# A change to a kernel

A Trainium2 kernel in Tile for eight cores. Each change is traced through the code before it is run; then its result is given, and at the end why.

## The inputs

From the reference program:

~~~python
kernel_name = 'mk_adj_resnorm_d2_adj_r2_ae2b60'
_drawn_inputs = setup_float32
def setup_float32(seed: int=0):
    np.random.seed(seed)
    _w = jnp.asarray
    def _rec_inputs():
        import jax
        import jax.numpy as jnp
        _gk = jax.random.key(0)
        x = -0.000929 + 1 * jax.random.normal(jax.random.fold_in(_gk, 1), (4096, 128), jnp.float32)
        _a = jax.random.bernoulli(jax.random.fold_in(_gk, 2), 0.00390625, (4096, 4096))
        _a = jnp.logical_or(_a, jnp.eye(4096, dtype=bool))
        _af = _a.astype(jnp.float32)
        _af = _af * jax.random.uniform(jax.random.fold_in(_gk, 3), (4096, 4096), jnp.float32, 0.05, 1)
        adj = _af
        return (x, adj)
    x, adj = _rec_inputs()
    def _L0_gnn_setup():
        import jax, jax.numpy as jnp
        import numpy as np
        N = 4096
        H = 128
        key = jax.random.key(0)
        k_x, k_A, k_W = jax.random.split(key, 3)
        x = jax.random.normal(k_x, (N, H), dtype=jnp.float32)
        A = jax.random.uniform(k_A, (N, N), dtype=jnp.float32)
        alpha = jnp.array([0.5], dtype=jnp.float32)
        bound = 1.0 / np.sqrt(H)
        W = jax.random.uniform(k_W, (H, H), dtype=jnp.float32, minval=-bound, maxval=bound)
        b = jnp.zeros((H,), dtype=jnp.float32)
        t = jnp.zeros((1,), dtype=jnp.float32)
        return {'t': t, 'x': x, 'A': A, 'alpha': alpha, 'W': W, 'b': b}
    _L0_gnn_all = _L0_gnn_setup()
    _L0_gnn_in = {k: v for k, v in _L0_gnn_all.items() if k in ('t', 'alpha', 'W', 'b')}
    del _L0_gnn_all
    def _L1_gnn_setup():
        import jax, jax.numpy as jnp
        import numpy as np
        K = 5
        TAU = 0.5
        N = 4096
        IN_DIM = 128
        OUT_DIM = 128
        def _cheb_coeff(k_order: int, tau: float) -> jnp.ndarray:
            ks = jnp.arange(k_order, dtype=jnp.float32)
            x_k = jnp.cos(jnp.pi * (ks + 0.5) / k_order)
            return 2.0 / k_order * jnp.exp(-tau * x_k)
        key = jax.random.key(0)
        k1, k2, k3 = jax.random.split(key, 3)
        x = jax.random.normal(k1, (N, IN_DIM), dtype=jnp.float32)
        laplacian = jax.random.normal(k2, (N, N), dtype=jnp.float32) / np.sqrt(N)
        limit = np.sqrt(6.0 / (IN_DIM + OUT_DIM))
        theta = jax.random.uniform(k3, (K, IN_DIM, OUT_DIM), dtype=jnp.float32, minval=-limit, maxval=limit)
        return {'x': x, 'laplacian': laplacian, 'theta': theta}
    _L1_gnn_all = _L1_gnn_setup()
    _L1_gnn_in = {k: v for k, v in _L1_gnn_all.items() if k in ('theta',)}
    del _L1_gnn_all
    return {'x': x, 'adj': adj, 'L0_gnn_t': _L0_gnn_in['t'], 'L0_gnn_alpha': _L0_gnn_in['alpha'], 'L0_gnn_W': _L0_gnn_in['W'], 'L0_gnn_b': _L0_gnn_in['b'], 'L1_gnn_theta': _L1_gnn_in['theta']}
def setup_float32(seed=0):
    import zlib
    import numpy as np
    out = dict(_drawn_inputs(seed))
    spreads = {'L0_gnn_b': (0.0, 0.1)}
    factors = {}
    for name, (base, spread) in spreads.items():
        noise = np.random.default_rng([zlib.crc32(name.encode()), seed]).standard_normal(out[name].shape)
        drawn = base * np.exp(spread * noise) if base else spread * noise
        out[name] = jnp.asarray(drawn.astype(out[name].dtype))
    for name, factor in factors.items():
        out[name] = (out[name] * factor).astype(out[name].dtype)
    return out
def setup_inputs():
    return {k: jnp.asarray(v).astype(jnp.bfloat16) for k, v in setup_float32(0).items()}
~~~

## The kernel

This version passes the check below.

~~~python
import math
from concourse import bass
from concourse import mybir
NC = 8
P = 128
D = 128
N = 4096
RPC = N // NC
IB = RPC // P
NCH = N // P
K = 5
TAU = 0.5
EPS = 1e-5
BF = mybir.dt.bfloat16
F32 = mybir.dt.float32
ALU = mybir.AluOpType
ACT = mybir.ActivationFunctionType
ENG = mybir.EngineType
def input_shard_spec():
    rows = (("core_a", "core_b", "hbm"), None)
    return {"adj": rows}
def _coeffs():
    return [2.0 / K * math.exp(-TAU * math.cos(math.pi * (k + 0.5) / K)) for k in range(K)]
def kernel(tc, ins, outs):
    nc = tc.nc
    x, adj = ins["x"], ins["adj"]
    W, bvec, alpha, theta = ins["L0_gnn_W"], ins["L0_gnn_b"], ins["L0_gnn_alpha"], ins["L1_gnn_theta"]
    out = outs[0]
    ck = _coeffs()
    LCH = 16
    with (
        tc.sbuf_pool(name="big", bufs=1) as big,
        tc.sbuf_pool(name="sm", bufs=1) as sm,
        tc.sbuf_pool(name="wk", bufs=4) as wk,
        tc.psum_pool(name="tps", bufs=4) as tps,
        tc.psum_pool(name="aps", bufs=1) as aps,
        tc.manual_schedule(engines={ENG.PE, ENG.DVE, ENG.Activation, ENG.Pool}),
    ):
        NR = NC // 2
        A = [[big.tile([P, 2 * RPC], BF, name=f"A{i}_{R}") for R in range(NR)] for i in range(IB)]
        AT = [[big.tile([P, 2, IB, P], BF, name=f"AT{i}_{R}") for R in range(NR)] for i in range(IB)]
        XS = [big.tile([P, 2, 2, 256], BF, name=f"XS{R}") for R in range(NR)]
        WX = D + 2
        xall = [big.tile([P, 2, IB, WX], BF, name=f"xall{R}") for R in range(NR)]
        x_sb = sm.tile([P, IB, D], BF, name="x_sb")
        w_sb = sm.tile([P, D], BF, name="w_sb")
        b_sb = sm.tile([P, D], BF, name="b_sb")
        a_sb = sm.tile([P, 1], BF, name="a_sb")
        th4_sb = sm.tile([P, D], BF, name="th4_sb")
        th_sb = sm.tile([P, K - 1, D], BF, name="th_sb")
        adj_v = adj[:, :].rearrange("(h p q) n -> h q p n", h=2, q=2)
        ident = sm.tile([P, P], BF, name="ident")
        warm = sm.tile([P, 512], BF, name="warm")
        eps_t = sm.tile([P, 1], F32, name="eps_t")
        sq = sm.tile([P, 1], F32, name="sq")
        nc.gpsimd.memset(ident[:], 0.0)
        nc.gpsimd.affine_select(
            out=ident[:], in_=ident[:], compare_op=ALU.not_equal, fill=1.0, base=0, pattern=[[-1, P]], channel_multiplier=1
        )
        nc.vector.memset(warm[:], 0.0)
        nc.vector.memset(eps_t[:], EPS)
        for R in range(NR):
            nc.vector.memset(xall[R][:, :, :, D:], 1.0)
        nc.scalar.dma_start(out=w_sb[:], in_=W[:, :])
        nc.scalar.dma_start(out=a_sb[:], in_=alpha[:].partition_broadcast(P))
        nc.scalar.activation(out=sq[:], in_=eps_t[:], func=ACT.Sqrt, bias=eps_t[:, 0:1])
        pid = nc.gpsimd.partition_id()
        nc.gpsimd.dma_start(
            out=x_sb[:].rearrange("p (h q) d -> p h (q d)", h=2),
            in_=x[bass.ds(pid * RPC, RPC), :].rearrange("(h p q) d -> p h (q d)", h=2, q=2),
        )
        def load_a(i, R, c0=0, c1=2 * RPC):
            nc.sync.dma_start(out=A[i][R][:, c0:c1], in_=adj_v[i // 2, i % 2, :, R * 2 * RPC + c0 : R * 2 * RPC + c1])
        def load_x(R):
            nc.sync.dma_start(
                out=XS[R][:],
                in_=x[R * 2 * RPC : (R + 1) * 2 * RPC, :].rearrange("(r h p q) d -> p r h (q d)", r=2, h=2, q=2),
            )
        load_a(0, 0, 0, RPC)
        load_a(0, 0, RPC, 2 * RPC)
        load_x(0)
        load_a(1, 0)
        load_a(0, 1)
        load_x(1)
        load_a(1, 1)
        load_a(2, 0)
        load_a(0, 2)
        load_x(2)
        load_a(1, 2)
        load_a(0, 3)
        load_x(3)
        load_a(1, 3)
        nc.sync.dma_start(out=b_sb[:], in_=bvec[:].partition_broadcast(P))
        load_a(2, 1)
        nc.sync.dma_start(out=th4_sb[:], in_=theta[K - 1, :, :])
        for i, R in [(2, 2), (2, 3), (3, 0), (3, 1), (3, 2), (3, 3)]:
            load_a(i, R)
        nc.sync.dma_start(out=th_sb[:], in_=theta[: K - 1, :, :].rearrange("k d o -> d k o"))
        wps = tps.tile([P, 512], F32, name="tp", tag="tp")
        def filler(n):
            for _ in range(n):
                nc.tensor.matmul(out=wps[:], lhsT=warm[:, :P], rhs=warm[:], start=True, stop=True)
        filler(6)
        a_f = sm.tile([P, 1], F32, name="a_f")
        oma = sm.tile([P, 1], F32, name="oma")
        xo = sm.tile([P, IB, D], F32, name="xo")
        eall = [big.tile([P, IB, NC, D], BF, name=f"eall{s}") for s in range(4)]
        yall = [big.tile([P, NC, 2, D], BF, name=f"yall{h}") for h in range(2)]
        ths = sm.tile([P, K, D], BF, name="ths")
        wT = sm.tile([P, D], BF, name="wT")
        x1b = sm.tile([P, IB, D], BF, name="x1b")
        x1T = sm.tile([P, RPC], BF, name="x1T")
        e = [sm.tile([P, IB, D], BF, name=f"e{s}") for s in range(4)]
        yb = sm.tile([P, IB, D], BF, name="yb")
        out_v = out[:, :].rearrange("(r h p q) d -> h p r q d", r=NC, h=2, q=2)
        with tc.collective(
            replica_groups=[list(range(NC))],
            shared_outs=[t[:] for t in yall + eall],
            sems=16 + 4,
        ) as cc:
            sem = cc.sems
            acc = [aps.tile([P, 512], F32, name=f"acc{i}", tag=f"acc{i}") for i in range(IB)]
            def T(i, R, eng):
                tp = tps.tile([P, 2, IB, P], BF, name="tp", tag="tp")
                for rr in range(2):
                    for g in range(IB):
                        c0 = rr * RPC + (g // 2) * 256 + g % 2
                        nc.tensor.transpose(out=tp[:, rr, g, :], in_=A[i][R][:, c0 : c0 + 255 : 2], identity=ident[:])
                if eng == "v":
                    nc.vector.tensor_copy(out=AT[i][R][:], in_=tp[:])
                else:
                    nc.scalar.copy(out=AT[i][R][:], in_=tp[:])
            def put_x(R, eng):
                e_ = nc.vector if eng == "v" else nc.gpsimd
                e_.tensor_copy(out=xall[R][:, :, :, :D], in_=XS[R][:].rearrange("p r h (q d) -> p r (h q) d", q=2))
            def w_transpose():
                tp = tps.tile([P, 1024], BF, name="tp", tag="tp")
                nc.tensor.transpose(out=tp[:, :P], in_=w_sb[:], identity=ident[:])
                nc.scalar.copy(out=wT[:], in_=tp[:, :P])
            def m0(i, R):
                for rr in range(2):
                    for g in range(IB):
                        nc.tensor.matmul(
                            out=acc[i][:, :WX], lhsT=AT[i][R][:, rr, g, :], rhs=xall[R][:, rr, g, :],
                            start=(R == 0 and rr == 0 and g == 0), stop=(R == NR - 1 and rr == 1 and g == IB - 1),
                        )
            def ln_stats(z):
                st = wk.tile([P, 6], F32, name="st", tag="st")
                mv = wk.tile([P, 2], F32, name="mv", tag="mv")
                rs = wk.tile([P, 1], F32, name="rs", tag="rs")
                nc.vector.bn_stats(out=st[:], in_=z)
                nc.vector.bn_aggr(out=mv[:], in_=st[:])
                nc.scalar.activation(out=rs[:], in_=mv[:, 1:2], func=ACT.Sqrt, bias=eps_t[:, 0:1])
                return mv, rs
            def ln_apply(z, dst, mv, rs):
                nc.vector.reciprocal(out=rs[:], in_=rs[:])
                nc.vector.tensor_scalar(out=dst, in0=z, scalar1=mv[:, 0:1], scalar2=rs[:, 0:1], op0=ALU.subtract, op1=ALU.mult)
            t0 = {}
            def tail0_a(i):
                ab = wk.tile([P, D], BF, name="ab", tag="ab")
                dgt = wk.tile([P, 1], F32, name="dgt", tag="dgt")
                inv = wk.tile([P, 1], F32, name="inv", tag="inv")
                nc.vector.scalar_tensor_tensor(
                    out=ab[:], in0=acc[i][:, :D], scalar=a_f[:, 0:1], in1=xo[:, i, :], op0=ALU.mult, op1=ALU.add
                )
                dg = dgt[:]
                nc.vector.tensor_scalar(
                    out=dg, in0=acc[i][:, D : D + 1], scalar1=a_f[:, 0:1], scalar2=oma[:, 0:1], op0=ALU.mult, op1=ALU.add
                )
                nc.vector.scalar_tensor_tensor(out=inv[:], in0=dg, scalar=0.0, in1=dg, op0=ALU.is_equal, op1=ALU.add)
                nc.vector.reciprocal(out=inv[:], in_=inv[:])
                nc.vector.scalar_tensor_tensor(out=inv[:], in0=dg, scalar=0.0, in1=inv[:], op0=ALU.not_equal, op1=ALU.mult)
                t0[i] = [ab, inv]
            def tail0_t(i):
                tp = tps.tile([P, 1024], BF, name="tp", tag="tp")
                nc.tensor.transpose(out=tp[:, :P], in_=t0[i][0][:], identity=ident[:])
                abT = wk.tile([P, D], BF, name="abT", tag="abT")
                nc.scalar.copy(out=abT[:], in_=tp[:, :P])
                t0[i].append(abT)
            def tail0_w(i):
                ab, inv, abT = t0[i]
                ps = tps.tile([P, 512], F32, name="tp", tag="tp")
                nc.tensor.matmul(out=ps[:, :D], lhsT=abT[:], rhs=wT[:], start=True, stop=True)
                u = wk.tile([P, D], F32, name="u", tag="u")
                z = wk.tile([P, D], F32, name="z", tag="z")
                nc.vector.scalar_tensor_tensor(out=u[:], in0=ps[:, :D], scalar=inv[:, 0:1], in1=b_sb[:], op0=ALU.mult, op1=ALU.add)
                nc.vector.scalar_tensor_tensor(out=z[:], in0=u[:], scalar=0.0, in1=x_sb[:, i, :], op0=ALU.max, op1=ALU.add)
                t0[i] = (z, *ln_stats(z[:]))
            def tail0_n(i):
                z, mv, rs = t0[i]
                ln_apply(z[:], x1b[:, i, :], mv, rs)
            def tx(i):
                tp = tps.tile([P, 1024], BF, name="tp", tag="tp")
                nc.tensor.transpose(out=tp[:, :P], in_=x1b[:, i, :], identity=ident[:])
                nc.scalar.copy(out=x1T[:, i * P : (i + 1) * P], in_=tp[:, :P])
            def send(s, i):
                inc = cc.remote_dma_broadcast_einops(
                    eall[s][:, i, :, :], e[s][:, i, :], remote_sem=sem[s * 4 + i], repeat="R p f -> S p R f"
                )
                cc.wait_inc(sem[s * 4 + i], inc, acquire=[eall[s][:, i, :, :]])
            def e4(i):
                ps = tps.tile([P, 512], F32, name="tp", tag="tp")
                nc.tensor.matmul(out=ps[:, :D], lhsT=x1T[:, i * P : (i + 1) * P], rhs=ths[:, 4, :], start=True, stop=True)
                nc.scalar.copy(out=e[0][:, i, :], in_=ps[:, :D])
                send(0, i)
            stage_acc = {}
            tt = sm.tile([P, IB, D], F32, name="tt")
            def pre_final(i):
                nc.gpsimd.tensor_scalar(out=tt[:, i, :], in0=e[2][:, i, :], scalar1=-0.5, scalar2=None, op0=ALU.mult)
                nc.gpsimd.tensor_tensor(out=tt[:, i, :], in0=tt[:, i, :], in1=x1b[:, i, :], op=ALU.add)
            def acc_mm(s, i, lhsT, rhs, stop):
                start = (s, i) not in stage_acc
                if start:
                    stage_acc[s, i] = aps.tile([P, 512], F32, name=f"acc{i}", tag=f"acc{i}")
                nc.tensor.matmul(out=stage_acc[s, i][:, :D], lhsT=lhsT, rhs=rhs, start=start, stop=stop)
            def base(s, i):
                acc_mm(s, i, x1T[:, i * P : (i + 1) * P], ths[:, 3 - s, :], False)
            def unit(s, i, g, last=False):
                for r in range(NC):
                    acc_mm(s, i, AT[i][r // 2][:, r % 2, g, :], eall[s][:, g, r, :], last and r == NC - 1)
            def fin(s, i):
                a = stage_acc[s, i][:, :D]
                if s == 0:
                    nc.vector.tensor_scalar(out=e[1][:, i, :], in0=a, scalar1=2.0, scalar2=None, op0=ALU.mult)
                elif s == 1:
                    nc.vector.scalar_tensor_tensor(out=e[2][:, i, :], in0=a, scalar=2.0, in1=e[0][:, i, :], op0=ALU.mult, op1=ALU.subtract)
                elif s == 2:
                    nc.vector.scalar_tensor_tensor(out=e[3][:, i, :], in0=e[1][:, i, :], scalar=-0.5, in1=a, op0=ALU.mult, op1=ALU.add)
                if s < 3:
                    send(s + 1, i)
                    return
                z2 = wk.tile([P, D], F32, name="z2", tag="z2")
                nc.vector.tensor_tensor(out=z2[:], in0=tt[:, i, :], in1=a, op=ALU.add)
                ln_apply(z2[:], yb[:, i, :], *ln_stats(z2[:]))
                inc = cc.remote_dma_broadcast_einops(yall[i // 2][:, :, i % 2, :], yb[:, i, :], remote_sem=sem[16 + i], repeat="R p f -> S p R f")
                cc.wait_inc(sem[16 + i], inc, acquire=[yall[i // 2][:, :, i % 2, :]])
                if i % 2 == 1:
                    nc.sync.dma_start(out=out_v[i // 2], in_=yall[i // 2][:])
            def small():
                nc.vector.tensor_copy(out=a_f[:], in_=a_sb[:])
                nc.vector.tensor_scalar(out=oma[:], in0=a_sb[:], scalar1=-1.0, scalar2=1.0, op0=ALU.mult, op1=ALU.add)
            def own_x():
                nc.vector.tensor_scalar(out=xo[:], in0=x_sb[:], scalar1=oma[:, 0:1], scalar2=None, op0=ALU.mult)
            def theta4():
                nc.gpsimd.tensor_scalar(out=ths[:, 4, :], in0=th4_sb[:], scalar1=2.0 * ck[4], scalar2=None, op0=ALU.mult)
            def thetas():
                for k in range(4):
                    nc.gpsimd.tensor_scalar(out=ths[:, k, :], in0=th_sb[:, k, :], scalar1=ck[k], scalar2=None, op0=ALU.mult)
            named = {"small": small, "own": own_x, "th4": theta4, "th": thetas, "W": w_transpose}
            tails = {"a": tail0_a, "t": tail0_t, "w": tail0_w, "n": tail0_n, "x": tx, "e": e4}
            order = """
                T00v W X0v m00 T10s T01v m10 X1v small m01 T11s T20v m11 own T02s m20 X2p T12v m02 T03s m12 X3p T13v
                m03 a0 T21s m13 t0 T22v a1 m21 w0 T23s t1 m22 th4 n0 T30v w1 m23 a2 x0 T31s t2 n1 m30 e0
                T32v x1 w2 m31 e1 T33s m32 n2 u00 x2 m33 a3 e2 u10 t3 u20 u30 w3 u01 th u11 u21 n3 u31 x3 u02 e3 u12 u22 u32
            """
            for o in order.split():
                if o in named:
                    named[o]()
                elif o[0] == "T":
                    T(int(o[1]), int(o[2]), o[3])
                elif o[0] == "X":
                    put_x(int(o[1]), o[2])
                elif o[0] == "m":
                    m0(int(o[1]), int(o[2]))
                elif o[0] == "u":
                    unit(0, int(o[1]), int(o[2]))
                else:
                    tails[o[0]](int(o[1]))
            for i in range(4):
                base(0, i)
            for i in range(4):
                unit(0, i, 3, last=True)
                fin(0, i)
            for s in range(1, 4):
                if s < 3:
                    pre = [(0, 0), (1, 0), (0, 1), (1, 1), (0, 2), (1, 2), (2, 0), (2, 1)]
                    post = [(0, 3), (1, 3), (2, 2), (2, 3), (3, 0), (3, 1), (3, 2), (3, 3)]
                else:
                    pre = [(0, 0), (1, 0), (0, 1), (1, 1), (0, 2), (1, 2), (2, 0)]
                    post = [(0, 3), (1, 3), (2, 1), (2, 2), (2, 3), (3, 0), (3, 1), (3, 2), (3, 3)]
                for i, g in pre:
                    unit(s, i, g)
                for i in range(4):
                    base(s, i)
                if s == 3:
                    for i in range(4):
                        pre_final(i)
                for i, g in post:
                    unit(s, i, g, last=(g == 3))
                    if g == 3:
                        fin(s, i)
~~~

## The check

Each version is built for the chip and then run in the instruction-level simulator with its race detector on. The run must end, and the outputs must be finite and agree with the reference within bounds. A version can fail by a data race, a semaphore race, a deadlock, NaN or inf, wrong values, a read of memory that it has not written, or a refusal by the build. The simulator fills memory that was never written with NaN and refuses most reads of bytes that still belong to an earlier tile. Tile gives a tile its slot at its first write; tiles of one tag take their slots in the order in which the code first writes them, while other ready work may be reordered; a deadlock over slots is found when the kernel is built.

## Change 1, to the kernel above

~~~diff
--- before.py
+++ after.py
@@ -19,6 +19,126 @@
 def input_shard_spec():
     rows = (("core_a", "core_b", "hbm"), None)
     return {"adj": rows}
+NR = NC // 2
+LOADS = "A00a A00b X0 A10 A01 X1 A11 A20 A02 X2 A12 A03 X3 A13 b A21 t4 A22 A23 A30 A31 A32 A33 th".split()
+COST = {"A": 794, "X": 794, "b": 182, "t4": 182, "th": 728}
+def plan(loads=LOADS, first=9866, own_at=15000):
+    arrive, t, idx = {}, first, {}
+    for n, l in enumerate(loads):
+        c = COST.get(l) or COST[l[0]] / (2 if l[-1] in "ab" and len(l) == 4 else 1)
+        t += c
+        if n == 1:
+            t += 240
+        if t > own_at and "own" not in arrive:
+            t += 397
+            arrive["own"] = t + 1600
+        arrive[l.rstrip("ab") if len(l) == 4 else l] = t + 1270
+        idx[l[:3]] = n
+    steps = {}
+    def add(name, eng, dur, deps, prio, alloc=False, frees=None, at=0):
+        engs = dur if isinstance(dur, dict) else {eng: dur}
+        steps[name] = dict(engs=engs, deps=deps, prio=prio, alloc=alloc, frees=frees, at=at)
+    PE_V, V_PE, VV = 190, 170, 130
+    add(("small",), "v", 140, [], -50, at=13500)
+    add(("own",), "v", 396, [(("small",), VV)], -50, at=arrive["own"])
+    add(("W",), "t", 66, [], 3.5, alloc=True, at=12400)
+    add(("Wc",), "s", 158, [(("W",), PE_V)], -60, frees=("W",))
+    add(("th4",), "p", 492, [], -10, at=arrive["t4"])
+    for k in range(K - 1):
+        add(("th", k), "p", 492, [], 50 - k, at=arrive["th"])
+    for R in range(NR):
+        if R < 2:
+            add(("X", R), "v", 335, [], -40, at=arrive[f"X{R}"])
+        else:
+            add(("X", R), "p", 976, [], -40, at=arrive[f"X{R}"])
+    for i in range(IB):
+        for R in range(NR):
+            n = idx[f"A{i}{R}"]
+            add(("T", i, R), "t", 528, [], n - 1.5, alloc=True, at=arrive[f"A{i}{R}"])
+            add(("V", i, R), None, {"v": 598, "s": 904}, [(("T", i, R), PE_V)], n, frees=("T", i, R))
+            deps = [(("V", i, R), V_PE), (("X", R), V_PE)]
+            if R:
+                deps.append((("m", i, R - 1), 0))
+            add(("m", i, R), "t", 540, deps, max(n, idx[f"X{R}"]))
+        last = ("m", i, NR - 1)
+        c = -100 + i
+        add(("ab", i), "v", 263, [(last, PE_V), (("own",), VV)], c)
+        add(("dg", i), "v", 186, [(last, PE_V), (("small",), VV), (("ab", i), 0)], c)
+        add(("i1", i), "v", 70, [(("dg", i), VV)], c + 5)
+        add(("i2", i), "v", 75, [(("i1", i), VV)], c + 5)
+        add(("i3", i), "v", 70, [(("i2", i), VV)], c + 5)
+        add(("tt", i), "t", 66, [(("ab", i), V_PE)], c, alloc=True)
+        add(("tc", i), "s", 158, [(("tt", i), PE_V)], c, frees=("tt", i))
+        add(("w", i), "t", 66, [(("tc", i), V_PE), (("Wc",), V_PE)], c, alloc=True)
+        add(("u", i), "v", 263, [(("w", i), PE_V), (("i3", i), VV)], c, frees=("w", i))
+        add(("z", i), "v", 202, [(("u", i), VV)], c)
+        add(("bs", i), "v", 202, [(("z", i), VV)], c)
+        add(("ba", i), "v", 75, [(("bs", i), VV)], c)
+        add(("sq", i), "s", 188, [(("ba", i), VV)], c)
+        add(("rc", i), "v", 75, [(("sq", i), VV)], c)
+        add(("ap", i), "v", 256, [(("rc", i), VV)], c)
+        add(("x1", i), "t", 66, [(("ap", i), V_PE)], c, alloc=True)
+        add(("xc", i), "s", 158, [(("x1", i), PE_V)], c, frees=("x1", i))
+        add(("e4", i), "t", 66, [(("xc", i), V_PE), (("th4",), V_PE)], c, alloc=True)
+        add(("ec", i), "s", 158, [(("e4", i), PE_V)], c, frees=("e4", i))
+        add(("send", 0, i), "p", 150, [(("ec", i), 100)], c)
+    pre = [(0, 0), (1, 0), (0, 1), (1, 1), (0, 2), (1, 2), (2, 0), (2, 1)]
+    post = [(0, 3), (1, 3), (2, 2), (2, 3), (3, 0), (3, 1), (3, 2), (3, 3)]
+    for s in range(4):
+        for i in range(IB):
+            dep = [(("fin", s - 1, i), V_PE)] if s else [(("dg", i), V_PE)]
+            add(("base", s, i), "t", 66, dep + [(("xc", i), V_PE), (("th", 3 - s), V_PE)], 1000 + 100 * s + 10 + i / 10)
+            for g in range(IB):
+                o = (pre + post).index((i, g))
+                if s == 0:
+                    o = g * 4 + i
+                o += 10 if o >= 8 else 0
+                d = [(("send", s, g), 2250)] + ([(("V", i, R), V_PE) for R in range(NR)] if s == 0 else [])
+                add(("unit", s, i, g), "t", 528, dep + d, 1000 + 100 * s + o)
+            parts = [(("unit", s, i, g), PE_V) for g in range(IB)] + [(("base", s, i), PE_V)]
+            c = -200 + i
+            if s < 3:
+                add(("fin", s, i), "v", 263, parts, c)
+                add(("send", s + 1, i), "p", 150, [(("fin", s, i), 100)], c)
+            else:
+                add(("pf", i), "p", 900, [(("fin", 1, i), VV), (("ap", i), VV)], 100 + i, at=0)
+                add(("fin", 3, i), "v", 202, parts + [(("pf", i), VV)], c)
+                add(("fbs", i), "v", 202, [(("fin", 3, i), VV)], c)
+                add(("fba", i), "v", 75, [(("fbs", i), VV)], c)
+                add(("fsq", i), "s", 188, [(("fba", i), VV)], c)
+                add(("frc", i), "v", 75, [(("fsq", i), VV)], c)
+                add(("fap", i), "v", 256, [(("frc", i), VV)], c)
+                add(("fsend", i), "p", 150, [(("fap", i), 100)], c)
+    free = {"t": 11900, "v": 9500, "s": 12000, "p": 9500}
+    started, ended, ring, order = {}, {}, [], []
+    todo = dict(steps)
+    rank = {n: j for j, n in enumerate(steps)}
+    freed_by = {st["frees"]: n for n, st in steps.items() if st["frees"]}
+    while todo:
+        best = None
+        for name, st in todo.items():
+            if any(d not in ended for d, _ in st["deps"]):
+                continue
+            ready = max([st["at"]] + [ended[d] + l for d, l in st["deps"]])
+            if st["alloc"] and len(ring) >= 4:
+                rel = freed_by[ring[-4]]
+                if rel not in ended:
+                    continue
+                ready = max(ready, ended[rel] + 150)
+            for e, dur in st["engs"].items():
+                begin = max(ready, free[e])
+                key = (begin, st["prio"], begin + dur, rank[name])
+                if best is None or key < best[0]:
+                    best = (key, name, e, begin, dur)
+        _, name, e, begin, dur = best
+        started[name], ended[name] = begin, begin + dur
+        free[e] = begin + dur
+        if todo[name]["alloc"]:
+            ring.append(name)
+        order.append((begin, name, e))
+        del todo[name]
+    order.sort(key=lambda o: o[0])
+    return order, ended
 def _coeffs():
     return [2.0 / K * math.exp(-TAU * math.cos(math.pi * (k + 0.5) / K)) for k in range(K)]
 def kernel(tc, ins, outs):
@@ -36,7 +156,6 @@
         tc.psum_pool(name="aps", bufs=1) as aps,
         tc.manual_schedule(engines={ENG.PE, ENG.DVE, ENG.Activation, ENG.Pool}),
     ):
-        NR = NC // 2
         A = [[big.tile([P, 2 * RPC], BF, name=f"A{i}_{R}") for R in range(NR)] for i in range(IB)]
         AT = [[big.tile([P, 2, IB, P], BF, name=f"AT{i}_{R}") for R in range(NR)] for i in range(IB)]
         XS = [big.tile([P, 2, 2, 256], BF, name=f"XS{R}") for R in range(NR)]
@@ -50,14 +169,14 @@
         th_sb = sm.tile([P, K - 1, D], BF, name="th_sb")
         adj_v = adj[:, :].rearrange("(h p q) n -> h q p n", h=2, q=2)
         ident = sm.tile([P, P], BF, name="ident")
-        warm = sm.tile([P, 512], BF, name="warm")
+        warm = sm.tile([P, P], BF, name="warm")
         eps_t = sm.tile([P, 1], F32, name="eps_t")
         sq = sm.tile([P, 1], F32, name="sq")
+        nc.vector.memset(warm[:], 0.0)
         nc.gpsimd.memset(ident[:], 0.0)
         nc.gpsimd.affine_select(
             out=ident[:], in_=ident[:], compare_op=ALU.not_equal, fill=1.0, base=0, pattern=[[-1, P]], channel_multiplier=1
         )
-        nc.vector.memset(warm[:], 0.0)
         nc.vector.memset(eps_t[:], EPS)
         for R in range(NR):
             nc.vector.memset(xall[R][:, :, :, D:], 1.0)
@@ -65,10 +184,6 @@
         nc.scalar.dma_start(out=a_sb[:], in_=alpha[:].partition_broadcast(P))
         nc.scalar.activation(out=sq[:], in_=eps_t[:], func=ACT.Sqrt, bias=eps_t[:, 0:1])
         pid = nc.gpsimd.partition_id()
-        nc.gpsimd.dma_start(
-            out=x_sb[:].rearrange("p (h q) d -> p h (q d)", h=2),
-            in_=x[bass.ds(pid * RPC, RPC), :].rearrange("(h p q) d -> p h (q d)", h=2, q=2),
-        )
         def load_a(i, R, c0=0, c1=2 * RPC):
             nc.sync.dma_start(out=A[i][R][:, c0:c1], in_=adj_v[i // 2, i % 2, :, R * 2 * RPC + c0 : R * 2 * RPC + c1])
         def load_x(R):
@@ -76,31 +191,23 @@
                 out=XS[R][:],
                 in_=x[R * 2 * RPC : (R + 1) * 2 * RPC, :].rearrange("(r h p q) d -> p r h (q d)", r=2, h=2, q=2),
             )
-        load_a(0, 0, 0, RPC)
-        load_a(0, 0, RPC, 2 * RPC)
-        load_x(0)
-        load_a(1, 0)
-        load_a(0, 1)
-        load_x(1)
-        load_a(1, 1)
-        load_a(2, 0)
-        load_a(0, 2)
-        load_x(2)
-        load_a(1, 2)
-        load_a(0, 3)
-        load_x(3)
-        load_a(1, 3)
-        nc.sync.dma_start(out=b_sb[:], in_=bvec[:].partition_broadcast(P))
-        load_a(2, 1)
-        nc.sync.dma_start(out=th4_sb[:], in_=theta[K - 1, :, :])
-        for i, R in [(2, 2), (2, 3), (3, 0), (3, 1), (3, 2), (3, 3)]:
-            load_a(i, R)
-        nc.sync.dma_start(out=th_sb[:], in_=theta[: K - 1, :, :].rearrange("k d o -> d k o"))
+        for l in LOADS:
+            if l[0] == "A":
+                c0, c1 = {"a": (0, RPC), "b": (RPC, 2 * RPC)}.get(l[3:], (0, 2 * RPC))
+                load_a(int(l[1]), int(l[2]), c0, c1)
+            elif l[0] == "X":
+                load_x(int(l[1]))
+            elif l == "b":
+                nc.sync.dma_start(out=b_sb[:], in_=bvec[:].partition_broadcast(P))
+            elif l == "t4":
+                nc.sync.dma_start(out=th4_sb[:], in_=theta[K - 1, :, :])
+            else:
+                nc.sync.dma_start(out=th_sb[:], in_=theta[: K - 1, :, :].rearrange("k d o -> d k o"))
         wps = tps.tile([P, 512], F32, name="tp", tag="tp")
         def filler(n):
             for _ in range(n):
-                nc.tensor.matmul(out=wps[:], lhsT=warm[:, :P], rhs=warm[:], start=True, stop=True)
-        filler(6)
+                nc.tensor.matmul(out=wps[:, :P], lhsT=warm[:], rhs=warm[:], start=True, stop=True)
+        filler(26)
         a_f = sm.tile([P, 1], F32, name="a_f")
         oma = sm.tile([P, 1], F32, name="oma")
         xo = sm.tile([P, IB, D], F32, name="xo")
@@ -120,172 +227,163 @@
         ) as cc:
             sem = cc.sems
             acc = [aps.tile([P, 512], F32, name=f"acc{i}", tag=f"acc{i}") for i in range(IB)]
-            def T(i, R, eng):
-                tp = tps.tile([P, 2, IB, P], BF, name="tp", tag="tp")
+            tmp = {}
+            def ps_bf():
+                return tps.tile([P, 1024], BF, name="tp", tag="tp")
+            def ps_f():
+                return tps.tile([P, 512], F32, name="tp", tag="tp")
+            def work(name, cols, dt=F32):
+                return wk.tile([P, cols], dt, name=name, tag=name)
+            def small(e):
+                nc.vector.tensor_copy(out=a_f[:], in_=a_sb[:])
+                nc.vector.tensor_scalar(out=oma[:], in0=a_sb[:], scalar1=-1.0, scalar2=1.0, op0=ALU.mult, op1=ALU.add)
+            def own(e):
+                nc.vector.tensor_scalar(out=xo[:], in0=x_sb[:], scalar1=oma[:, 0:1], scalar2=None, op0=ALU.mult)
+            def T(e, i, R):
+                tp = tmp["T", i, R] = ps_bf()
                 for rr in range(2):
                     for g in range(IB):
                         c0 = rr * RPC + (g // 2) * 256 + g % 2
-                        nc.tensor.transpose(out=tp[:, rr, g, :], in_=A[i][R][:, c0 : c0 + 255 : 2], identity=ident[:])
-                if eng == "v":
-                    nc.vector.tensor_copy(out=AT[i][R][:], in_=tp[:])
+                        k = rr * IB + g
+                        nc.tensor.transpose(out=tp[:, k * P : (k + 1) * P], in_=A[i][R][:, c0 : c0 + 255 : 2], identity=ident[:])
+            def V(e, i, R):
+                dst, src = AT[i][R][:].rearrange("p r g f -> p (r g f)"), tmp["T", i, R][:]
+                if e == "v":
+                    nc.vector.tensor_copy(out=dst, in_=src)
                 else:
-                    nc.scalar.copy(out=AT[i][R][:], in_=tp[:])
-            def put_x(R, eng):
-                e_ = nc.vector if eng == "v" else nc.gpsimd
-                e_.tensor_copy(out=xall[R][:, :, :, :D], in_=XS[R][:].rearrange("p r h (q d) -> p r (h q) d", q=2))
-            def w_transpose():
-                tp = tps.tile([P, 1024], BF, name="tp", tag="tp")
-                nc.tensor.transpose(out=tp[:, :P], in_=w_sb[:], identity=ident[:])
-                nc.scalar.copy(out=wT[:], in_=tp[:, :P])
-            def m0(i, R):
+                    nc.scalar.copy(out=dst, in_=src)
+            def X(e, R):
+                eng = nc.vector if e == "v" else nc.gpsimd
+                eng.tensor_copy(out=xall[R][:, :, :, :D], in_=XS[R][:].rearrange("p r h (q d) -> p r (h q) d", q=2))
+            def W_(e):
+                tmp["W"] = ps_bf()
+                nc.tensor.transpose(out=tmp["W"][:, :P], in_=w_sb[:], identity=ident[:])
+            def Wc(e):
+                nc.scalar.copy(out=wT[:], in_=tmp["W"][:, :P])
+            def th4(e):
+                nc.gpsimd.tensor_scalar(out=ths[:, 4, :], in0=th4_sb[:], scalar1=2.0 * ck[4], scalar2=None, op0=ALU.mult)
+            def th(e, k):
+                nc.gpsimd.tensor_scalar(out=ths[:, k, :], in0=th_sb[:, k, :], scalar1=ck[k], scalar2=None, op0=ALU.mult)
+            def m(e, i, R):
                 for rr in range(2):
                     for g in range(IB):
                         nc.tensor.matmul(
                             out=acc[i][:, :WX], lhsT=AT[i][R][:, rr, g, :], rhs=xall[R][:, rr, g, :],
                             start=(R == 0 and rr == 0 and g == 0), stop=(R == NR - 1 and rr == 1 and g == IB - 1),
                         )
-            def ln_stats(z):
-                st = wk.tile([P, 6], F32, name="st", tag="st")
-                mv = wk.tile([P, 2], F32, name="mv", tag="mv")
-                rs = wk.tile([P, 1], F32, name="rs", tag="rs")
-                nc.vector.bn_stats(out=st[:], in_=z)
-                nc.vector.bn_aggr(out=mv[:], in_=st[:])
-                nc.scalar.activation(out=rs[:], in_=mv[:, 1:2], func=ACT.Sqrt, bias=eps_t[:, 0:1])
-                return mv, rs
-            def ln_apply(z, dst, mv, rs):
-                nc.vector.reciprocal(out=rs[:], in_=rs[:])
-                nc.vector.tensor_scalar(out=dst, in0=z, scalar1=mv[:, 0:1], scalar2=rs[:, 0:1], op0=ALU.subtract, op1=ALU.mult)
-            t0 = {}
-            def tail0_a(i):
-                ab = wk.tile([P, D], BF, name="ab", tag="ab")
-                dgt = wk.tile([P, 1], F32, name="dgt", tag="dgt")
-                inv = wk.tile([P, 1], F32, name="inv", tag="inv")
+            def ab(e, i):
+                tmp["ab", i] = work("ab", D, BF)
                 nc.vector.scalar_tensor_tensor(
-                    out=ab[:], in0=acc[i][:, :D], scalar=a_f[:, 0:1], in1=xo[:, i, :], op0=ALU.mult, op1=ALU.add
-                )
-                dg = dgt[:]
+                    out=tmp["ab", i][:], in0=acc[i][:, :D], scalar=a_f[:, 0:1], in1=xo[:, i, :], op0=ALU.mult, op1=ALU.add
+                )
+            def dg(e, i):
+                tmp["dg", i], tmp["inv", i] = work("dg", 1), work("inv", 1)
                 nc.vector.tensor_scalar(
-                    out=dg, in0=acc[i][:, D : D + 1], scalar1=a_f[:, 0:1], scalar2=oma[:, 0:1], op0=ALU.mult, op1=ALU.add
-                )
-                nc.vector.scalar_tensor_tensor(out=inv[:], in0=dg, scalar=0.0, in1=dg, op0=ALU.is_equal, op1=ALU.add)
-                nc.vector.reciprocal(out=inv[:], in_=inv[:])
-                nc.vector.scalar_tensor_tensor(out=inv[:], in0=dg, scalar=0.0, in1=inv[:], op0=ALU.not_equal, op1=ALU.mult)
-                t0[i] = [ab, inv]
-            def tail0_t(i):
-                tp = tps.tile([P, 1024], BF, name="tp", tag="tp")
-                nc.tensor.transpose(out=tp[:, :P], in_=t0[i][0][:], identity=ident[:])
-                abT = wk.tile([P, D], BF, name="abT", tag="abT")
-                nc.scalar.copy(out=abT[:], in_=tp[:, :P])
-                t0[i].append(abT)
-            def tail0_w(i):
-                ab, inv, abT = t0[i]
-                ps = tps.tile([P, 512], F32, name="tp", tag="tp")
-                nc.tensor.matmul(out=ps[:, :D], lhsT=abT[:], rhs=wT[:], start=True, stop=True)
-                u = wk.tile([P, D], F32, name="u", tag="u")
-                z = wk.tile([P, D], F32, name="z", tag="z")
-                nc.vector.scalar_tensor_tensor(out=u[:], in0=ps[:, :D], scalar=inv[:, 0:1], in1=b_sb[:], op0=ALU.mult, op1=ALU.add)
-                nc.vector.scalar_tensor_tensor(out=z[:], in0=u[:], scalar=0.0, in1=x_sb[:, i, :], op0=ALU.max, op1=ALU.add)
-                t0[i] = (z, *ln_stats(z[:]))
-            def tail0_n(i):
-                z, mv, rs = t0[i]
-                ln_apply(z[:], x1b[:, i, :], mv, rs)
-            def tx(i):
-                tp = tps.tile([P, 1024], BF, name="tp", tag="tp")
-                nc.tensor.transpose(out=tp[:, :P], in_=x1b[:, i, :], identity=ident[:])
-                nc.scalar.copy(out=x1T[:, i * P : (i + 1) * P], in_=tp[:, :P])
-            def send(s, i):
+                    out=tmp["dg", i][:], in0=acc[i][:, D : D + 1], scalar1=a_f[:, 0:1], scalar2=oma[:, 0:1], op0=ALU.mult, op1=ALU.add
+                )
+            def i1(e, i):
+                d_ = tmp["dg", i][:]
+                nc.vector.scalar_tensor_tensor(out=tmp["inv", i][:], in0=d_, scalar=0.0, in1=d_, op0=ALU.is_equal, op1=ALU.add)
+            def i2(e, i):
+                nc.vector.reciprocal(out=tmp["inv", i][:], in_=tmp["inv", i][:])
+            def i3(e, i):
+                v_ = tmp["inv", i][:]
+                nc.vector.scalar_tensor_tensor(out=v_, in0=tmp["dg", i][:], scalar=0.0, in1=v_, op0=ALU.not_equal, op1=ALU.mult)
+            def tt_(e, i):
+                tmp["abp", i] = ps_bf()
+                nc.tensor.transpose(out=tmp["abp", i][:, :P], in_=tmp["ab", i][:], identity=ident[:])
+            def tc_(e, i):
+                tmp["abT", i] = work("abT", D, BF)
+                nc.scalar.copy(out=tmp["abT", i][:], in_=tmp["abp", i][:, :P])
+            def w(e, i):
+                tmp["wp", i] = ps_f()
+                nc.tensor.matmul(out=tmp["wp", i][:, :D], lhsT=tmp["abT", i][:], rhs=wT[:], start=True, stop=True)
+            def u(e, i):
+                tmp["u", i] = work("u", D)
+                nc.vector.scalar_tensor_tensor(
+                    out=tmp["u", i][:], in0=tmp["wp", i][:, :D], scalar=tmp["inv", i][:, 0:1], in1=b_sb[:], op0=ALU.mult, op1=ALU.add
+                )
+            def z(e, i):
+                tmp["z", i] = work("z", D)
+                nc.vector.scalar_tensor_tensor(out=tmp["z", i][:], in0=tmp["u", i][:], scalar=0.0, in1=x_sb[:, i, :], op0=ALU.max, op1=ALU.add)
+            def bs(e, i, k="z"):
+                tmp["st", i] = work("st", 6)
+                nc.vector.bn_stats(out=tmp["st", i][:], in_=tmp[k, i][:])
+            def ba(e, i):
+                tmp["mv", i], tmp["rs", i] = work("mv", 2), work("rs", 1)
+                nc.vector.bn_aggr(out=tmp["mv", i][:], in_=tmp["st", i][:])
+            def sq_(e, i):
+                nc.scalar.activation(out=tmp["rs", i][:], in_=tmp["mv", i][:, 1:2], func=ACT.Sqrt, bias=eps_t[:, 0:1])
+            def rc(e, i):
+                nc.vector.reciprocal(out=tmp["rs", i][:], in_=tmp["rs", i][:])
+            def ap(e, i, k="z", dst=None):
+                nc.vector.tensor_scalar(
+                    out=(dst or x1b)[:, i, :], in0=tmp[k, i][:], scalar1=tmp["mv", i][:, 0:1], scalar2=tmp["rs", i][:, 0:1],
+                    op0=ALU.subtract, op1=ALU.mult,
+                )
+            def x1(e, i):
+                tmp["xp", i] = ps_bf()
+                nc.tensor.transpose(out=tmp["xp", i][:, :P], in_=x1b[:, i, :], identity=ident[:])
+            def xc(e, i):
+                nc.scalar.copy(out=x1T[:, i * P : (i + 1) * P], in_=tmp["xp", i][:, :P])
+            def e4(e, i):
+                tmp["ep", i] = ps_f()
+                nc.tensor.matmul(out=tmp["ep", i][:, :D], lhsT=x1T[:, i * P : (i + 1) * P], rhs=ths[:, 4, :], start=True, stop=True)
+            def ec(eng, i):
+                nc.scalar.copy(out=e[0][:, i, :], in_=tmp["ep", i][:, :D])
+            def send(eng, s, i):
                 inc = cc.remote_dma_broadcast_einops(
                     eall[s][:, i, :, :], e[s][:, i, :], remote_sem=sem[s * 4 + i], repeat="R p f -> S p R f"
                 )
                 cc.wait_inc(sem[s * 4 + i], inc, acquire=[eall[s][:, i, :, :]])
-            def e4(i):
-                ps = tps.tile([P, 512], F32, name="tp", tag="tp")
-                nc.tensor.matmul(out=ps[:, :D], lhsT=x1T[:, i * P : (i + 1) * P], rhs=ths[:, 4, :], start=True, stop=True)
-                nc.scalar.copy(out=e[0][:, i, :], in_=ps[:, :D])
-                send(0, i)
-            stage_acc = {}
+            group = {}
+            def piece(s, i):
+                if (s, i) not in group:
+                    group[s, i] = [aps.tile([P, 512], F32, name=f"acc{i}", tag=f"acc{i}"), 0]
+                group[s, i][1] += 1
+                return group[s, i][0][:, :D], group[s, i][1] == 1, group[s, i][1] == 5
+            def base(eng, s, i):
+                o, first, last = piece(s, i)
+                nc.tensor.matmul(out=o, lhsT=x1T[:, i * P : (i + 1) * P], rhs=ths[:, 3 - s, :], start=first, stop=last)
+            def unit(eng, s, i, g):
+                o, first, last = piece(s, i)
+                for r in range(NC):
+                    nc.tensor.matmul(
+                        out=o, lhsT=AT[i][r // 2][:, r % 2, g, :], rhs=eall[s][:, g, r, :],
+                        start=first and r == 0, stop=last and r == NC - 1,
+                    )
             tt = sm.tile([P, IB, D], F32, name="tt")
-            def pre_final(i):
+            def pf(eng, i):
                 nc.gpsimd.tensor_scalar(out=tt[:, i, :], in0=e[2][:, i, :], scalar1=-0.5, scalar2=None, op0=ALU.mult)
                 nc.gpsimd.tensor_tensor(out=tt[:, i, :], in0=tt[:, i, :], in1=x1b[:, i, :], op=ALU.add)
-            def acc_mm(s, i, lhsT, rhs, stop):
-                start = (s, i) not in stage_acc
-                if start:
-                    stage_acc[s, i] = aps.tile([P, 512], F32, name=f"acc{i}", tag=f"acc{i}")
-                nc.tensor.matmul(out=stage_acc[s, i][:, :D], lhsT=lhsT, rhs=rhs, start=start, stop=stop)
-            def base(s, i):
-                acc_mm(s, i, x1T[:, i * P : (i + 1) * P], ths[:, 3 - s, :], False)
-            def unit(s, i, g, last=False):
-                for r in range(NC):
-                    acc_mm(s, i, AT[i][r // 2][:, r % 2, g, :], eall[s][:, g, r, :], last and r == NC - 1)
-            def fin(s, i):
-                a = stage_acc[s, i][:, :D]
+            def fin(eng, s, i):
+                a = group[s, i][0][:, :D]
                 if s == 0:
                     nc.vector.tensor_scalar(out=e[1][:, i, :], in0=a, scalar1=2.0, scalar2=None, op0=ALU.mult)
                 elif s == 1:
                     nc.vector.scalar_tensor_tensor(out=e[2][:, i, :], in0=a, scalar=2.0, in1=e[0][:, i, :], op0=ALU.mult, op1=ALU.subtract)
                 elif s == 2:
                     nc.vector.scalar_tensor_tensor(out=e[3][:, i, :], in0=e[1][:, i, :], scalar=-0.5, in1=a, op0=ALU.mult, op1=ALU.add)
-                if s < 3:
-                    send(s + 1, i)
-                    return
-                z2 = wk.tile([P, D], F32, name="z2", tag="z2")
-                nc.vector.tensor_tensor(out=z2[:], in0=tt[:, i, :], in1=a, op=ALU.add)
-                ln_apply(z2[:], yb[:, i, :], *ln_stats(z2[:]))
+                else:
+                    tmp["z2", i] = work("z2", D)
+                    nc.vector.tensor_tensor(out=tmp["z2", i][:], in0=tt[:, i, :], in1=a, op=ALU.add)
+            def fsend(eng, i):
                 inc = cc.remote_dma_broadcast_einops(yall[i // 2][:, :, i % 2, :], yb[:, i, :], remote_sem=sem[16 + i], repeat="R p f -> S p R f")
                 cc.wait_inc(sem[16 + i], inc, acquire=[yall[i // 2][:, :, i % 2, :]])
                 if i % 2 == 1:
                     nc.sync.dma_start(out=out_v[i // 2], in_=yall[i // 2][:])
-            def small():
-                nc.vector.tensor_copy(out=a_f[:], in_=a_sb[:])
-                nc.vector.tensor_scalar(out=oma[:], in0=a_sb[:], scalar1=-1.0, scalar2=1.0, op0=ALU.mult, op1=ALU.add)
-            def own_x():
-                nc.vector.tensor_scalar(out=xo[:], in0=x_sb[:], scalar1=oma[:, 0:1], scalar2=None, op0=ALU.mult)
-            def theta4():
-                nc.gpsimd.tensor_scalar(out=ths[:, 4, :], in0=th4_sb[:], scalar1=2.0 * ck[4], scalar2=None, op0=ALU.mult)
-            def thetas():
-                for k in range(4):
-                    nc.gpsimd.tensor_scalar(out=ths[:, k, :], in0=th_sb[:, k, :], scalar1=ck[k], scalar2=None, op0=ALU.mult)
-            named = {"small": small, "own": own_x, "th4": theta4, "th": thetas, "W": w_transpose}
-            tails = {"a": tail0_a, "t": tail0_t, "w": tail0_w, "n": tail0_n, "x": tx, "e": e4}
-            order = """
-                T00v W X0v m00 T10s T01v m10 X1v small m01 T11s T20v m11 own T02s m20 X2p T12v m02 T03s m12 X3p T13v
-                m03 a0 T21s m13 t0 T22v a1 m21 w0 T23s t1 m22 th4 n0 T30v w1 m23 a2 x0 T31s t2 n1 m30 e0
-                T32v x1 w2 m31 e1 T33s m32 n2 u00 x2 m33 a3 e2 u10 t3 u20 u30 w3 u01 th u11 u21 n3 u31 x3 u02 e3 u12 u22 u32
-            """
-            for o in order.split():
-                if o in named:
-                    named[o]()
-                elif o[0] == "T":
-                    T(int(o[1]), int(o[2]), o[3])
-                elif o[0] == "X":
-                    put_x(int(o[1]), o[2])
-                elif o[0] == "m":
-                    m0(int(o[1]), int(o[2]))
-                elif o[0] == "u":
-                    unit(0, int(o[1]), int(o[2]))
-                else:
-                    tails[o[0]](int(o[1]))
-            for i in range(4):
-                base(0, i)
-            for i in range(4):
-                unit(0, i, 3, last=True)
-                fin(0, i)
-            for s in range(1, 4):
-                if s < 3:
-                    pre = [(0, 0), (1, 0), (0, 1), (1, 1), (0, 2), (1, 2), (2, 0), (2, 1)]
-                    post = [(0, 3), (1, 3), (2, 2), (2, 3), (3, 0), (3, 1), (3, 2), (3, 3)]
-                else:
-                    pre = [(0, 0), (1, 0), (0, 1), (1, 1), (0, 2), (1, 2), (2, 0)]
-                    post = [(0, 3), (1, 3), (2, 1), (2, 2), (2, 3), (3, 0), (3, 1), (3, 2), (3, 3)]
-                for i, g in pre:
-                    unit(s, i, g)
-                for i in range(4):
-                    base(s, i)
-                if s == 3:
-                    for i in range(4):
-                        pre_final(i)
-                for i, g in post:
-                    unit(s, i, g, last=(g == 3))
-                    if g == 3:
-                        fin(s, i)
+            emit = {
+                "small": small, "own": own, "T": T, "V": V, "X": X, "W": W_, "Wc": Wc, "th4": th4, "th": th, "m": m,
+                "ab": ab, "dg": dg, "i1": i1, "i2": i2, "i3": i3, "tt": tt_, "tc": tc_, "w": w, "u": u, "z": z,
+                "bs": bs, "ba": ba, "sq": sq_, "rc": rc, "ap": ap, "x1": x1, "xc": xc, "e4": e4, "ec": ec,
+                "send": send, "base": base, "unit": unit, "pf": pf, "fin": fin, "fsend": fsend,
+                "fbs": lambda eng, i: bs(eng, i, "z2"), "fba": ba, "fsq": sq_, "frc": rc,
+                "fap": lambda eng, i: ap(eng, i, "z2", yb),
+            }
+            for _, (name, *args), eng in plan()[0]:
+                emit[name](eng, *args)
+                if (name, *args) == ("X", 2):
+                    nc.gpsimd.dma_start(
+                        out=x_sb[:].rearrange("p (h q) d -> p h (q d)", h=2),
+                        in_=x[bass.ds(pid * RPC, RPC), :].rearrange("(h p q) d -> p h (q d)", h=2, q=2),
+                    )
~~~

### Trace

**Step 1. Hunks in order.**
- New module-level `NR`, `LOADS`, `COST` and `plan`: pure Python that simulates times and returns step names sorted by begin time.
- `NR` leaves the kernel body.
- `warm` shrinks to `[P, P]`, and its memset moves ahead of the Pool memset.
- The early `nc.gpsimd.dma_start(out=x_sb...)` is removed.
- The Sync loads become a loop over `LOADS`.
- The filler goes from 6 matmuls of 512 columns to 26 of 128.
- The helpers are split into smaller pieces, most of them on one engine, that pass tiles through `tmp` or `group`. PSUM tag `tp` (4 slots), tags `acc0..3` (1 slot each), the `wk` tags (4 slots each) and 20 semaphores stay.
- The hand-written `order` becomes `for _, (name, *args), eng in plan()[0]`, with the `x_sb` load issued right after step `("X", 2)`.

**Step 2. Loads.** `"A00a"` gives `l[3:] == "a"`, columns 0..512; `"A00b"` gives 512..1024; `"A10"` gives `""`, the full 1024. The order A00a, A00b, X0, A10, A01, X1, A11, A20, A02, X2, ... th equals the removed list. `b`, `t4` and `th` fill `b_sb`, `th4_sb` and `th_sb` before any compute piece is emitted. These bytes have writers.

**Step 3. Filler.** `wps[:, :P]` takes `warm[:]` as both operands, 128 x 128, after the memset. Nothing reads `wps`. Its slot frees after the filler. Legal.

**Step 4. Who writes `x_sb` before its readers?** The readers are `own` (`in0=x_sb[:]`) and `z` (`in1=x_sb[:, i, :]`). The only writer is now the `nc.gpsimd.dma_start` under `if (name, *args) == ("X", 2)`. So the place of `("own",)` relative to `("X", 2)` in the plan matters, and `own`'s deps list only `("small",)`. The arrival times by hand, with `first=9866`:
- A00a: t=10263. A00b: 10660+240=10900, arrives 12170.
- X0: t=11694, arrives 12964. A10: 12488, 13758. A01: 13282, 14552.
- X1: 14076, 15346. A11: 14870, 16140.
- A20: 15664 exceeds 15000, so t=16061 and `arrive["own"]` = 17661. A20 arrives 17331.
- A02: 16855, 18125. X2: 17649, arrives 18919.

`("X", 2)` has `at=18919` on "p", so it cannot begin before 18919. `own` may begin from 17661 once "v" is free.

**Step 5. The "v" engine up to that point.**
- T00 on "t" 12170-12698, then W 12698-12764. V00 is ready at 12698+190=12888. Both copy engines are free, and the tie at equal begin goes to the shorter: "v" 12888-13486.
- X0 on "v" 13486-13821. `small` 13821-13961.
- T10 13758-14286, m00 14286-14826, V10 on "v" 14476-15074.
- T01 14826-15354, X1 on "v" 15346-15681. V01 is ready at 15544 with "v" busy, so "s" takes it, 15544-16448.
- T11 16140-16668, V11 on "v" 16858-17456.
- T20 17331-17859, so V20 is not ready before 18049.

"v" is thus free from 17456, and `own` begins at 17661. Even a slip in this hand count cannot reverse the order: `own` has priority -50, below every V or X, so it would wait at most for one straddling 598 step, about 18259, still under 18919.

**Step 6. What that order emits.** `order.sort(key=lambda o: o[0])` places `own` (17661) before `("X", 2)` (18919). The loop therefore emits

`nc.vector.tensor_scalar(out=xo[:], in0=x_sb[:], scalar1=oma[:, 0:1], ...)`

while nothing has written `x_sb`; the `dma_start` into it is emitted later. Could the dependency tracker make `own` wait for that DMA? Dependencies come from the tile access history in trace order, so a write traced afterwards orders itself behind the read, never the reverse. Tile also gives `x_sb` its slot at its first write, so at the read the tile has neither a slot nor data. This is a read of unwritten memory on every core. Had the read been let through, NaN would enter `xo`, then `ab`.

**Step 7. PSUM ring `tp`.** Each allocation waits in the plan for the freer of `ring[-4]`, so that freer ends before the new step begins and is emitted earlier. All allocations lie on "t", whose begins rise. With `wps` one more tile precedes them, used only by the filler. No slot cycle.

**Step 8. Accumulator tags.** `base(0, i)` and `unit(0, i, g)` depend on `dg(i)`, which itself follows `ab(i)`, the last readers of the first `acc{i}`. Later stages depend on `fin(s-1, i)`. `piece` counts 1..5: the first of the five has `start`, the fifth `stop` on its last `r`, so each group clears its bits once. Each i owns its own bank. This is sound.

**Step 9. `wk` tags and semaphores.** `st`, `mv` and `rs` are used four times in layer 0 and four times at the end, with four slots; the earlier users end at `ap(i)`, long before `fbs`. `z2` has its own tag. Semaphores `s*4+i` for s 0..3 and `16+i` are each used once, as before. `ec` and `send` name their first parameter `eng`, so `e[0]` and `e[s]` reach the outer list. GpSimd touches only SBUF in `th4`, `th`, `pf` and X.

**Step 10. Weighing.** The tags, banks and semaphores hold up. The fault of steps 4 to 6 is fixed by the emission order and does not depend on run-time timing: `own` reads `x_sb` with no earlier writer. It is met early, ahead of any output. It may surface while the kernel is built or in the simulator; either way it is a read of memory never written. The forecast is G.

Verdict before the run: it reads memory that it has not written, or goes out of bounds (chance of passing: 4 in 100).

### Result

The version read memory that it had not written, or went out of bounds.

~~~text
concourse.bass_interp.WorkerFailure: Worker process crashed during simulation: 1 (exit code 1), 2 (exit code 1), 3 (exit code 1), 4 (exit code 1), 5 (exit code 1), 6 (exit code 1), 7 (exit code 1), 8 (exit code 1)
Worker 1 raised RuntimeError: Attempt to read data for sbuf tensor x_sb_151 (id: 46) accessed memory that's uninitialized
(The other workers' errors are in this exception's `raised`, and on stderr.)
~~~

## Trying a fix

Steps 4 to 6 found it: `x_sb_151` in worker 1's message is the `x_sb` that `own` reads before the load behind `("X", 2)` is emitted. A repair must order `own` after that step; a dependency in `plan` does so and keeps the late load.

~~~diff
--- before.py
+++ after.py
@@ -41,5 +41,5 @@
     PE_V, V_PE, VV = 190, 170, 130
     add(("small",), "v", 140, [], -50, at=13500)
-    add(("own",), "v", 396, [(("small",), VV)], -50, at=arrive["own"])
+    add(("own",), "v", 396, [(("small",), VV), (("X", 2), 2000)], -50, at=arrive["own"])
     add(("W",), "t", 66, [], 3.5, alloc=True, at=12400)
     add(("Wc",), "s", 158, [(("W",), PE_V)], -60, frees=("W",))
~~~

`own` now begins in the plan at least 2000 after `("X", 2)` ends, so the sort emits that step and its load first; `z` follows through `ab`. Moving `own` can shift other begins, but every dependency and `tp` release still precedes its user. The remaining risks are a pair of `fsend` steps in the wrong order before an output DMA, or a fault that the early stop hid, such as the dynamic load inside the collective. Chance of passing: 85 in 100.

The patched version passed the check.

The pass confirms that `x_sb` has its writer before `own`, and shows no second fault that the check can see; the patched version was not run on a chip. The patch cures the fault and keeps the load behind `("X", 2)`. It gives up the early place of `own`: 18919 + 976 + 2000 puts it at 21895 or later in the plan. The try's "must" is too strong: issuing the load before the loop, as the original kernel does, or at an earlier planned step that `own` depends on, would also mend it.

## Why change 1 failed

Dependencies follow the emitted order, so a read waits only for writes traced before it, and `plan` knew of no link between the load and its first reader. The original kernel was protected by its load standing before every reader.

The values could be wrong on a chip (not run): `own` would scale whatever bytes lay in `x_sb`, and `xo` feeds `ab`, the layer's aggregate.

The deciding rule, no read of unwritten memory, is the check's; the order comes from the code.

The trace in hindsight. The forecast was right. Steps 4 to 6 decided it, and their sequence holds. Step 6 goes too far in "neither a slot nor data": the message shows a read in simulation, so the build went through and the missing thing was data. That also settles step 10's "while the kernel is built or in the simulator": it was the simulator. Step 6's "on every core" fits eight crashed workers, though only one error is quoted. A deadlock over slots is found when the kernel is built, and the build of change 1 went through, as step 7 expects. The failing run stopped too early to test the accumulation of step 8 and the sends of step 9. The patched version ran to the end with the same tags, accumulator groups and semaphores and passed, which agrees with steps 7 to 9.

To carry over. When emission order comes from a computed plan, check that every load issued inside the loop is emitted before its first reader. A dependency of the readers on the step that triggers the load ensures this; without one, compare the begin times of the two steps.
